# A change to a kernel

A Trainium2 kernel in raw Bass for eight cores. Each change is traced through the code before it is run; then its result is given, and at the end why.

## The inputs

The reference program's inputs, by name, type and shape, before any split over the cores:

~~~text
L0_attn_x: float32 [4, 1024, 128]
L0_attn_ln_w: float32 [128]
L0_attn_ln_b: float32 [128]
L0_attn_W_in: float32 [128, 512]
L0_attn_conv_w: float32 [256, 1, 4]
L0_attn_conv_b: float32 [256]
L0_attn_W_xproj: float32 [256, 136]
L0_attn_W_dt: float32 [8, 256]
L0_attn_b_dt: float32 [256]
L0_attn_A_log: float32 [256, 64]
L0_attn_D: float32 [256]
L0_attn_W_out: float32 [256, 128]
L0_ffn_wqkv: float32 [2, 128, 1536]
L0_ffn_q_scale: float32 [2, 64]
L0_ffn_k_scale: float32 [2, 64]
L0_ffn_wo: float32 [2, 512, 128]
L0_ffn_ln_g: float32 [2, 128]
L0_ffn_ln_b: float32 [2, 128]
L0_ffn_w1: float32 [2, 128, 682]
L0_ffn_b1: float32 [2, 682]
L0_ffn_w2: float32 [2, 341, 128]
L0_ffn_b2: float32 [2, 128]
L0_c: float32 [4, 128]
L0_wmod: float32 [128, 768]
~~~

## The kernel

This version passes the check below. Parts that the changes do not touch are left out, as marked.

~~~python
from contextlib import ExitStack
import numpy as np
import concourse.bass as bass
from concourse import mybir
F32 = mybir.dt.float32
BF16 = mybir.dt.bfloat16
ALU = mybir.AluOpType
ACT = mybir.ActivationFunctionType
AX = mybir.AxisListType.X
P = 128
BATCHES = 4
CORES = 8
PARTS = CORES // BATCHES
L = 1024
BANK = 512
NC2 = L // BANK
D = 128
HALVES = 2
DI = HALVES * P
NS = 64
TAPS = 4
RANK = D // 16
GRP = 32
NG = 2 * NS // GRP
LAYERS = 2
HEADS = 8
DH = 64
WIN = 64
PAIRS = HEADS // 2
INNER = HEADS * DH
HID = int(D * 4 * 2 / 3)
FB = 3
FROWS = [min(P, HID - P * f) for f in range(FB)]
OWN = 9 * WIN
REACH = LAYERS * (WIN + 2)
HALO = 4
LIVE = OWN + HALO
WARM = L - LIVE
OFF = L - OWN
LW = LIVE // NC2
KEPT = L - OWN
assert OWN - REACH + HALO >= KEPT and LIVE % NC2 == 0
AW = OWN + WIN
CW = AW // NC2
A0 = L - AW
NWIN = OWN // WIN
CWIN = CW // WIN
ATILES = AW // P
BLOCKS = 2 * PAIRS
STEPS = NC2 * BLOCKS
CCOLS = [(WIN - HALO, CW), (CW, AW)]
FCOLS = [(WIN, CW), (CW, AW)]
TILES = BANK // P
T_BLOCKS = 4
T_PAIRS = T_BLOCKS // 2
TURNED = T_BLOCKS * P
UPRIGHT = LIVE - TURNED
T0 = L - TURNED
ROWS_B = 4
EARLY = 320
STATES = 3
TURNS = 4
DA_BANK = 4
HT_BANK = 3
UP_BANK = 2
POOL_SERIES = 1
EPS = 1e-5
GELU = "gelu_and_others"
EXP = "exp_and_others"
LOG = "natural_log"
SILU = "silu_and_others"
LOG_EXP = "natural_log_exp_and_others"
LN2 = float(np.log(2.0))
NORM_SHIFT = 20
LN_SLACK = 2e-7
class Steps:
    def __init__(self, eng, sem):
        self.eng, self.sem, self.k = eng, sem, 0
    def done(self, inst):
        inst.then_inc(self.sem, 1)
        self.k += 1
        return self.k
    def wait(self, k=None):
        self.eng.wait_ge(self.sem, self.k if k is None else k)
FFN_IN_ATTN = {7: [("wo", 0, 0)], 8: [("dev", 0, 0)], 9: [("var", 0, 0)], 11: [("norm", 0, 0)]}
FFN_BETWEEN = [[("ag", 0, 0), ("wo", 1, 0), ("ag", 0, 1), ("ag", 0, 2), ("dev", 1, 0), ("w2", 0, 0), ("var", 1, 0)],
               [("ag", 0, 0), ("wo", 1, 0), ("ag", 0, 1), ("dev", 1, 0), ("ag", 0, 2), ("var", 1, 0), ("w2", 0, 0)]]
FFN_IN_PROJ = {0: [("norm", 1, 0)], 1: [("ag", 1, 0)], 3: [("ag", 1, 1)], 4: [("ag", 1, 2)], 6: [("w2", 1, 0)]}
VALUES_AT = {8: (0, 1), 9: (2,), 10: (3,), 11: (4,)}
ACT_NORM_AT = {8: 0, 11: 1, 12: 2}
DVE_NORM_AT = {9: (0, 1), 10: (2, 3), 11: (4,), 12: (5,)}
QUERY_NORMS_AT = 12
INV_AT = (13, 14, 15, 16)
LATE_INV_AT = {1: range(0, 4)}
PREPARE_AT = range(11, 17)
WO_BANKS = (5, 4)
W2_BANKS = (3, 5)
def row_banks(ch, f, last):
    return (0, 1) if f == 1 and (ch == 0 or last) else (6, 7)
VECS = {"ln_w": 1, "ln_b": 1, "c": 1, "flag": 1, "conv_b": HALVES, "D": HALVES, "qk": 4 * LAYERS,
        "ln_g": LAYERS, "ln_b2": LAYERS, "b2": LAYERS, "b1": 2 * FB * LAYERS}
def adaln_block(nc, x, vecs, W_in, conv_w, W_xproj, W_dt, A_log, W_out, wqkv, wo, w1, w2, wmod,
                k_ident, k_centre, k_heads, k_spread, k_mask, k_tables, out):
    b_rows = nc.dram_tensor("b_rows", (NS, L), F32, kind="Internal").ap()
    c_rows = nc.dram_tensor("c_rows", (NS, UPRIGHT), F32, kind="Internal").ap()
    with ExitStack() as ctx:
        def sb(name, shape, dt=F32):
            return ctx.enter_context(nc.sbuf_tensor(name, shape, dt))
        def sem(name):
            return ctx.enter_context(nc.semaphore(name))
        ps = ctx.enter_context(nc.psum_tensor("ps", [P, 8, BANK], F32))
        def banks(first, n=NC2, rows=slice(0, P)):
            return ps[rows, first:first + n, :].rearrange("p a b -> p (a b)")
# ... lines 114 to 140 left out
        ARENA = 35700
        arena = sb("arena", [P, ARENA])
        used = [0]
        def carve(n):
            a = arena[:, used[0]:used[0] + n]
            used[0] += n
            assert used[0] <= ARENA, used[0]
            return a
        def carve3(a, n):
            return carve(a * n).rearrange("p (a n) -> p a n", a=a)
# ... lines 151 to 159 left out
        A = carve3(HALVES, NS)
# ... lines 161 to 163 left out
        diagD = carve3(HALVES, P)
        C_cols = carve3(T_BLOCKS, NS)
        C_up = carve3(NS, UPRIGHT)
        B_row = [carve(L) for _ in range(ROWS_B)]
# ... lines 168 to 171 left out
        du = carve3(HALVES, L)
        dBu = [carve3(HALVES, L) for _ in range(2)] + [u]
        hst_all = carve(STATES * HALVES * LIVE)
        hst = [hst_all[:, k * HALVES * LIVE:(k + 1) * HALVES * LIVE].rearrange("p (a n) -> p a n", a=HALVES)
               for k in range(STATES)]
        bc = carve(L)
        wmod_s = hst_all[:, 0:6 * D]
        convw = hst_all[:, 6 * D:6 * D + P * TAPS]
        dtr = lnB[0:RANK + 1, :]
        spY, spL = dBu[0], dBu[1]
        spT = hst_all[:, 6 * D + P * TAPS:6 * D + P * TAPS + HALVES * L].rearrange("p (a n) -> p a n", a=HALVES)
        LN_TILES = ((P, TILES), (P, TILES), (WIN, CWIN))
        N_SCALED = 6
        def decay(m):
            return banks(DA_BANK + NC2 * m)
        def pair_of(k):
            return slice(2 * k, 2 * k + 2)
        def layer_weights(take):
            return {"qkv": take(3 * INNER), "rot": take(2 * INNER), "o": take(PAIRS * D), "1": take(2 * HID),
                    "2": take(FB * D), "tables": take(4 * AW)}
# ... lines 192 to 194 left out
        def take_first(n):
            taken[0] += n
            return first_weights[:, taken[0] - n:taken[0]]
# ... lines 198 to 216 left out
        nrest = carve(CW)
        nparts = carve(CW // 2).bitcast(BF16)
        nmax = carve3(2, PAIRS)
        qinv = carve3(NWIN + 1, PAIRS)
        ssum = carve3(2, PAIRS)
        srec = carve3(2, PAIRS)
        fdev, fsq = lnB[:, 0:CW], lnB[:, BANK:BANK + CW]
        names = """consts_in mod_in mamba_in attn_in silu_c mod_ps mod_sb consts_ok prep_ok a_ok
            x_in ln_dev ln_sq ln_var_ps ln_eps ln_rstd ln_bc ln_kept hres_ok xn_ok xi_ps conv_ok xc_ps z_ps u_ok zs_ok
            dtr_ps dtr_ok bc_ps bc_ok b_out c_out c_in dt_ps sp_abs sp_y series_ok sp_ok du_ok
            ct_ps ct_ok dbu_ok dbp_ok tail_ok da_ok h_ok hc_ok y_acc ht_ps ht_ok yt_acc y_up silu_z gated gated_t back_ps gated_up
            mix_ps x1_ok batch_ok
            ident16_ok qbd_ok w0_in w1_in w0_ok w1_ok hs_ok v_ps v_ok v_moved qk_ps sq_ok ss_ps halves_ok raw_ok
            norm_log norm_exp norm_min norm_hi norm_rest norm_mid norm_ok inv_ps qcol_ps q_ok k_ok
            sim_ps max_ok exp_ok sum_ok rsum_ok prob_ok pt_ps pt_ok o_ps o_act o_dve wo_ps attn_ok fs_ok
            f_dev f_sq f_kept f_var f_eps f_rstd f_bc f_norm f_in ag_ps g_ok ff_ok w2_ps f_out
            end_ok stored
            vec_step act_step pool_step pool_series marks""".split()
        s = {n: sem(n) for n in names}
        b_in = [sem(f"b_in{k}") for k in range(ROWS_B)]
# ... lines 237 to 245 left out
        def layer_loads(l):
            full = (FB - 1) * P
            return [(w_qkv[l], wqkv[l]), (tables[l], k_tables),
                    (w_o[l], wo[l].rearrange("(a p) n -> p a n", p=P)), (w_1[l], w1[l]),
                    (w_2[l][:, 0:FB - 1, :], w2[l, 0:full].rearrange("(a p) n -> p a n", p=P)),
                    (w_2[l][0:FROWS[-1], FB - 1, :], w2[l, full:HID])]
        N_LOADS = len(layer_loads(0))
        weights_in, weights_ok = [s["w0_in"], s["w1_in"]], [s["w0_ok"], s["w1_ok"]]
        def head_halves(w):
            return w[:, 0:2 * INNER].rearrange("p (h a d) -> p h a d", a=2, d=DH // 2)
        def table(act, name):
            act.sem_inc(s["marks"], 1)
            act.preload_act_table_set(name)
        block = ctx.enter_context(nc.Block())
        @block.sync
        def _(sp):
            for dst, src in norm_loads:
                sp.dma_start(dst, src).then_inc(s["x_in"], 16)
            for dst, src in mod_loads:
                sp.dma_start(dst, src).then_inc(s["mod_in"], 16)
            for dst, src in mamba_loads:
                sp.dma_start(dst, src).then_inc(s["mamba_in"], 16)
            for dst, src in layer_loads(0):
                sp.dma_start(dst, src).then_inc(weights_in[0], 16)
            sp.dma_start(heads[:], k_heads).then_inc(s["consts_in"], 16)
            def b_load(G):
                sp.dma_start(B_row[G % ROWS_B], b_rows[G:G + 1].broadcast_to([P, L])).then_inc(b_in[G % ROWS_B], 16)
            sp.wait_ge(s["bc_ok"], NC2)
            sp.dma_start(b_rows, bc[0:NS]).then_inc(s["b_out"], 16)
            sp.dma_start(c_rows, bc[NS:2 * NS, WARM:T0]).then_inc(s["c_out"], 16)
            sp.wait_ge(s["b_out"], 16)
            for G in range(2):
                b_load(G)
            sp.wait_ge(s["c_out"], 16)
            sp.dma_start(C_up, c_rows.unsqueeze(0).broadcast_to([P, NS, UPRIGHT])).then_inc(s["c_in"], 16)
            for G in range(2, ROWS_B):
                b_load(G)
            for G in range(ROWS_B, NS):
                sp.wait_ge(s["dbu_ok"], HALVES + G - ROWS_B)
                if G > ROWS_B:
                    sp.wait_ge(s["dbp_ok"], HALVES * (G - ROWS_B))
                b_load(G)
            sp.wait_ge(s["batch_ok"], NC2)
            for dst, src in layer_loads(1):
                sp.dma_start(dst, src).then_inc(weights_in[1], 16)
            for l in range(LAYERS):
                sp.wait_ge(s["v_ok"], ATILES * (l + 1) + 2)
                sp.dma_start(vtok[0:WIN, 1:NWIN:2, :], vtok[WIN:P, 0:NWIN - 1:2, :]).then_inc(s["v_moved"], 16)
                sp.dma_start(vtok[WIN:P, 1:NWIN:2, :], vtok[0:WIN, 2:NWIN:2, :]).then_inc(s["v_moved"], 16)
            for ch, (c0, c1) in enumerate(FCOLS):
                sp.wait_ge(s["end_ok"], ch + 1)
                sp.dma_start(out[:, c0 - WIN:c1 - WIN], xT[:, A0 + c0:A0 + c1]).then_inc(s["stored"], 16)
            sp.wait_ge(s["stored"], 16 * NC2)
        @block.tensor
        def _(pe):
            def variances(bank, squares, t0, width, tiles):
                for t in range(tiles):
                    mm = pe.matmul(ps[0:width, bank, t:t + 1], squares[:, t0 + t * width:t0 + (t + 1) * width],
                                   mean_col[:], start=True, stop=True)
                return mm
            def on_all_rows(bank, ch, width, tiles):
                for t in range(tiles):
                    mm = pe.matmul(ps[:, bank, t * width:(t + 1) * width],
                                   rstd[0:width, ch, t:t + 1].broadcast_to([width, P]), ident[0:width, 0:width],
                                   start=True, stop=True)
                return mm
            def deviations(src, waits):
                for ch in range(NC2):
                    pe.wait_ge(*waits[ch])
                    x_ch = src(ch)
                    pe.matmul(ps[:, 4 + ch, 0:x_ch.shape[1]], centre[:], x_ch, start=True, stop=True)\
                        .then_inc(s["ln_dev"], 1)
            def ln_variances(q):
                for ch in range(NC2):
                    pe.wait_ge(s["ln_sq"], NC2 * q + ch + 1)
                    variances(6 + ch, lnB, ch * BANK, *LN_TILES[q]).then_inc(s["ln_var_ps"], 1)
            def ln_roots(q):
                for ch in range(NC2):
                    pe.wait_ge(s["ln_rstd"], NC2 * q + ch + 1)
                    on_all_rows(6 + ch, ch, *LN_TILES[q]).then_inc(s["ln_bc"], 1)
            def chunk(ap, ch, width=BANK, first=0):
                return ap[:, first + ch * width:first + (ch + 1) * width]
            for name in ("ss_ps", "pt_ps", "o_ps"):
# ... lines 329 to 350 left out
            for m in (1, 0):
                pe.wait_ge(s["u_ok"], HALVES - m)
                for ch in range(NC2):
                    mm = pe.matmul(ps[0:RANK, 2 + ch, :], w_x[:, m, 0:RANK], chunk(u[:, m, :], ch),
                                   start=(m == 1), stop=(m == 0), skip_group_check=True)
            mm.then_inc(s["dtr_ps"], 1)
            def bc_rows(ch):
                for m in range(HALVES):
                    mm = pe.matmul(ps[:, 4 + ch, :], w_x[:, m, RANK:], chunk(u[:, m, :], ch),
                                   start=(m == 0), stop=(m == HALVES - 1))
                mm.then_inc(s["bc_ps"], 1)
            def step_rows(m):
                for ch in range(NC2):
                    mm = pe.matmul(ps[:, 2 - 2 * m + ch, :], w_dt[0:RANK + 1, m * P:(m + 1) * P], chunk(dtr, ch),
                                   start=True, stop=True)
                mm.then_inc(s["dt_ps"], 1)
            pe.wait_ge(s["ln_kept"], NC2 * 2)
            bc_rows(0)
            pe.wait_ge(s["dtr_ok"], 1)
            step_rows(0)
            bc_rows(1)
# ... lines 372 to 378 left out
            mm.then_inc(s["z_ps"], 1)
            pe.wait_ge(s["bc_ok"], NC2)
            for m in range(HALVES):
                mm = pe.matmul(ps[:, 4, m * UPRIGHT:(m + 1) * UPRIGHT], w_in[:, DI + m * P:DI + (m + 1) * P],
                               xn[:, TAPS - 1 + WARM:TAPS - 1 + T0], start=(m == 0), stop=True, skip_group_check=True)
            mm.then_inc(s["z_ps"], 1)
            for b in range(T_BLOCKS):
                for m in range(HALVES):
                    mm = pe.matmul(ps[:, 5, b * NS:(b + 1) * NS], u[:, m, T0 + b * P:T0 + (b + 1) * P],
                                   w_x[:, m, RANK + NS:], start=(b == 0 and m == 0), stop=(m == HALVES - 1),
                                   skip_group_check=True)
            mm.then_inc(s["ct_ps"], 1)
            pe.wait_ge(s["du_ok"], HALVES)
            for b in range(T_BLOCKS):
                for m in range(HALVES):
                    pe.matmul(ps[:, b // 2, b % 2 * DI + m * P:b % 2 * DI + (m + 1) * P],
                              u[:, m, T0 + b * P:T0 + (b + 1) * P], diagD[:, m, :],
                              start=(b % 2 == 0 and m == 0), stop=False, skip_group_check=True)
            for m in range(HALVES):
                mm = pe.matmul(ps[:, UP_BANK, m * UPRIGHT:(m + 1) * UPRIGHT], diagD[:, m, :], u[:, m, WARM:T0],
                               start=(m == 0), stop=False, skip_group_check=True)
            mm.then_inc(s["y_acc"], 1)
            def turn_pair(G, k):
                bank = ps[:, HT_BANK if G < NS - 1 or k == 0 else 6, :]
                pe.wait_ge(s["h_ok"], HALVES * (G + 1))
                if G or k:
                    if G < NS - 1 or k == 0:
                        pe.wait_ge(s["ht_ok"], T_PAIRS * G + k)
                for b in range(2):
                    for m in range(HALVES):
                        tokens = slice(UPRIGHT + (2 * k + b) * P, UPRIGHT + (2 * k + b + 1) * P)
                        mm = pe.transpose(bank[:, b * DI + m * P:b * DI + (m + 1) * P], hst[G % STATES][:, m, tokens],
                                          ident[:])
                mm.then_inc(s["ht_ps"], 1)
            def sum_pair(G, k):
                pe.wait_ge(s["ht_ok"], T_PAIRS * G + k + 1)
                pe.matmul(ps[:, k, :], ident[:], turned_C[(T_PAIRS * G + k) % TURNS], start=False, stop=False,
                          skip_group_check=True).then_inc(s["yt_acc"], 1)
            def sum_upright(G):
                pe.wait_ge(s["hc_ok"], G + 1)
                pe.matmul(ps[:, UP_BANK, 0:HALVES * UPRIGHT], ident[:], up_C[G % 2].rearrange("p a n -> p (a n)"),
                          start=False, stop=False, skip_group_check=True).then_inc(s["y_up"], 1)
            for G in range(NS):
                turn_pair(G, 0)
                if G:
                    sum_pair(G - 1, 1)
                    sum_upright(G - 1)
                turn_pair(G, 1)
                sum_pair(G, 0)
            sum_pair(NS - 1, 1)
# ... lines 429 to 449 left out
            def project(l, st):
                ch, j = st // BLOCKS, st % BLOCKS
                c0, c1 = CCOLS[ch]
                col = (j % 2) * INNER + (j // 2) * P
                if j == 0:
                    pe.wait_ge(s["hs_ok"], NC2 * l + ch + 1)
                pe.wait_ge(s["halves_ok"], STEPS * l + st + 1)
                pe.matmul(ps[:, st % 2, 0:c1 - c0], w_qkv[l][:, col:col + P], hs[:, c0:c1], start=True, stop=True)
                pe.matmul(ps[:, 2 + st % 2, 0:c1 - c0], w_rot[l][:, col:col + P], hs[:, c0:c1],
                          start=True, stop=True).then_inc(s["qk_ps"], 1)
            def values(l, t):
                n = ATILES * l + t
                pe.wait_ge(s["v_ok"], n + 1)
                pe.matmul(ps[:, 6 + n % 2, :], hs[:, t * P:(t + 1) * P], w_qkv[l][:, 2 * INNER:],
                          start=True, stop=True).then_inc(s["v_ps"], 1)
            def norms(l, st):
                ch, j = st // BLOCKS, st % BLOCKS
                pe.wait_ge(s["sq_ok"], STEPS * l + st + 3)
                width = CCOLS[ch][1] - CCOLS[ch][0]
                pe.matmul(ps[0:3 * GRP, 4 + ch, 0:width], heads[:, j, :], qsq[:, st % 2, 0:width],
                          start=(j == 0), stop=(j == BLOCKS - 1)).then_inc(s["ss_ps"], 1)
            def query_norms(l, ch):
                pe.wait_ge(s["norm_min"], NC2 * l + ch + 1)
                c0 = CCOLS[ch][0]
                for w in range(max(ch * CWIN, 1), (ch + 1) * CWIN):
                    cols = slice(w * WIN - c0, (w + 1) * WIN - c0)
                    for h in range(2):
                        mm = pe.matmul(ps[h * DH:(h + 1) * DH, 4 + ch, w % CWIN * PAIRS:(w % CWIN + 1) * PAIRS],
                                       ninv[0:2 * BLOCKS, cols], ident[0:2 * BLOCKS, h:2 * BLOCKS:4],
                                       start=True, stop=True)
                mm.then_inc(s["qcol_ps"], 1)
            def inverse(l, f):
                ch, hp = f // PAIRS, f % PAIRS
                pe.wait_ge(s["norm_ok"], NC2 * l + ch + 1)
                if f > 1:
                    pe.wait_ge(s["k_ok"], NC2 * PAIRS * l + f)
                else:
                    pe.wait_ge(s["v_ok"], ATILES * (l + 1) + 2)
                width = CCOLS[ch][1] - CCOLS[ch][0]
                pe.matmul(ps[:, 6 + f % 2, 0:width], unhead[0:3 * GRP, 2 * hp + 1, :], nparts[0:3 * GRP, 0:width],
                          start=True, stop=True).then_inc(s["inv_ps"], 1)
            def scores(l, w):
                n = NWIN * l + w
                pe.wait_ge(s["exp_ok"], n + 1)
                if (w + 1) % CWIN in (0, 1):
                    pe.wait_ge(s["k_ok"], PAIRS * (NC2 * l + (w + 1) // CWIN + 1) + 1)
                pe.matmul(ps[:, n % 2, :], ident16[:], mask[:, min(w, 1), :], start=True, stop=False,
                          skip_group_check=True)
                for hp in range(PAIRS):
                    mm = pe.matmul(ps[:, n % 2, hp * P:(hp + 1) * P], qbd[:, hp, w + 1, :],
                                   kT[:, hp, w * WIN:(w + 2) * WIN], start=False, stop=True, skip_group_check=True)
                mm.then_inc(s["sim_ps"], 1)
            def turn(l, w):
                n = NWIN * l + w
                pe.wait_ge(s["prob_ok"], n + 3)
                pe.wait_ge(s["pt_ok"], n + 1)
                for hp in range(PAIRS):
                    mm = pe.transpose(ps[:, 2 + n % 2, hp * P:(hp + 1) * P], pr[:, n % 2, hp * P:(hp + 1) * P], ident[:])
                mm.then_inc(s["pt_ps"], 1)
            def weigh(l, w):
                n = NWIN * l + w
                pe.wait_ge(s["pt_ok"], n + 3)
                if w % 2:
                    pe.wait_ge(s["v_moved"], 32 * (l + 1))
                for half in ("o_act", "o_dve"):
                    pe.wait_ge(s[half], n + 1)
                for hp in range(PAIRS):
                    mm = pe.matmul(ps[:, 4, hp * P:(hp + 1) * P], vtok[:, w, hp * P:(hp + 1) * P],
                                   pT[:, n % 2, hp * P:(hp + 1) * P], start=True, stop=True)
                mm.then_inc(s["o_ps"], 1)
            def ffn(l, what, ch, f):
                K = NC2 * l + ch
# ... lines 522 to 532 left out
                if what == "dev":
                    pe.wait_ge(s["fs_ok"], K + 1)
                    if ch:
                        pe.wait_ge(s["f_in"], K)
                    pe.matmul(ps[:, 5, 0:width], centre[:], fs[:, c0:c1], start=True, stop=True).then_inc(s["f_dev"], 1)
                if what == "var":
                    pe.wait_ge(s["f_sq"], K + 1)
# ... lines 540 to 544 left out
                if what == "ag":
# ... lines 546 to 555 left out
                    pe.matmul(ps[0:rows, g_bank, 0:width], w_1[l][:, HID + o:HID + o + rows], fin[:, c0:c1],
                              start=True, stop=True).then_inc(s["ag_ps"], 1)
                if what == "w2":
                    for k, rows in enumerate(FROWS):
# ... lines 560 to 603 left out
        def _(act):
            own = Steps(act, s["act_step"])
            def ln_squares(q):
                width, tiles = LN_TILES[q]
                for ch in range(NC2):
                    act.wait_ge(s["ln_dev"], NC2 * q + ch + 1)
                    act.activation(lnB[:, ch * BANK:ch * BANK + width * tiles], ps[:, 4 + ch, 0:width * tiles],
                                   ACT.Square).then_inc(s["ln_sq"], 1)
            def ln_eps(q):
                width, tiles = LN_TILES[q]
                for ch in range(NC2):
                    act.wait_ge(s["ln_var_ps"], NC2 * q + ch + 1)
                    act.activation(ln_var[0:width, ch, 0:tiles], ps[0:width, 6 + ch, 0:tiles], ACT.Identity,
                                   bias=epsv[0:width, 0:1]).then_inc(s["ln_eps"], 1)
# ... lines 618 to 628 left out
            own.done(act.activation(A, A, ACT.Exp))
            own.wait()
            act.mul(A, A, -1.0).then_inc(s["a_ok"], 1)
            def rows_copy(ch):
                act.wait_ge(s["bc_ps"], ch + 1)
                act.copy(bc[:, ch * BANK:(ch + 1) * BANK], ps[:, 4 + ch, :]).then_inc(s["bc_ok"], 1)
            for m in range(HALVES):
                rows_copy(m)
                act.wait_ge(s["dt_ps"], m + 1)
                act.activation(spY[:, m, :], banks(2 - 2 * m), ACT.Abs).then_inc(s["sp_abs"], 1)
                act.wait_ge(s["sp_abs"], m + 1)
                act.activation(spY[:, m, :], spY[:, m, :], ACT.Exp, scale=-1.0).then_inc(s["sp_y"], 1)
            act.wait_ge(s["sp_y"], HALVES)
            table(act, LOG)
            for m in range(HALVES):
                act.activation(spL[:, m, :], spY[:, m, :], ACT.Ln, bias=epsv[:, 1:2]).then_inc(s["sp_ok"], 1)
            act.wait_ge(s["z_ps"], 1)
            act.copy(zt.rearrange("p a n -> p (a n)"), banks(6)).then_inc(s["zs_ok"], 1)
# ... lines 647 to 651 left out
            def decays(G, m):
                if G:
                    act.wait_ge(s["h_ok"], HALVES * (G - 1) + m + 1)
                act.activation(decay(m), steps[:, m, :], ACT.Exp, scale=A[:, m, G:G + 1]).then_inc(s["da_ok"], 1)
            def turned_outputs(G, k):
                n = T_PAIRS * G + k
                bank = ps[:, HT_BANK if G < NS - 1 or k == 0 else 6, :]
                act.wait_ge(s["ht_ps"], n + 1)
                if n >= TURNS:
                    act.wait_ge(s["yt_acc"], n - TURNS + 1)
                for b in range(2):
                    o = act.activation(turned_C[n % TURNS][:, b * DI:(b + 1) * DI], bank[:, b * DI:(b + 1) * DI], ACT.Copy,
                                       scale=C_cols[:, 2 * k + b, G:G + 1])
                o.then_inc(s["ht_ok"], 1)
# ... lines 666 to 688 left out
            def squares(l, st):
                n = STEPS * l + st
                act.wait_ge(s["qk_ps"], n + 1)
                act.wait_ge(s["ss_ps"], n + 1)
                width = CCOLS[st // BLOCKS][1] - CCOLS[st // BLOCKS][0]
                act.activation(qsq[:, st % 2, 0:width], ps[:, st % 2, 0:width], ACT.Square).then_inc(s["sq_ok"], 1)
            def value_copy(l, t):
                n = ATILES * l + t
                act.wait_ge(s["v_ps"], n + 1)
                act.copy(vtok[:, 2 * t, :], ps[:, 6 + n % 2, :]).then_inc(s["v_ok"], 1)
# ... lines 699 to 719 left out
            def exps(l, w):
                n = NWIN * l + w
                act.wait_ge(s["max_ok"], n + 1)
                act.wait_ge(s["prob_ok"], n + 1)
                for hp in range(PAIRS):
                    cols = slice(hp * P, (hp + 1) * P)
                    e = act.activation(ex[:, n % 2, cols], ps[:, n % 2, cols], ACT.Exp, bias=nmax[:, n % 2, hp:hp + 1],
                                       scale=qinv[:, w + 1, hp:hp + 1])
                e.then_inc(s["exp_ok"], 1)
            def turned(l, w):
                n = NWIN * l + w
                act.wait_ge(s["pt_ps"], n + 3)
                act.wait_ge(s["o_ps"], n + 1)
                act.copy(pT[:, n % 2, :], ps[:, 2 + n % 2, :]).then_inc(s["pt_ok"], 1)
            def head_out(l, w):
                act.wait_ge(s["o_ps"], NWIN * l + w + 3)
                act.copy(oT[0:DH, :, w * WIN:(w + 1) * WIN],
                         ps[0:DH, 4, :].rearrange("p (a i) -> p a i", i=P)[:, :, 0:WIN]).then_inc(s["o_act"], 1)
            def ffn(l, what, ch, f):
                K = NC2 * l + ch
# ... lines 740 to 755 left out
            def prepare_weights(l, part):
                if part == 0:
                    act.wait_ge(weights_in[l], 16 * N_LOADS)
                if part < 2:
                    act.copy(head_halves(w_rot[l])[:, :, part, :], head_halves(w_qkv[l])[:, :, 1 - part, :])\
                        .then_inc(weights_ok[l], 1)
                else:
                    t = part - 2
                    act.activation(tables[l][:, t, :], tables[l][:, t, :], ACT.Copy, scale=qv[:, l, t:t + 1])\
                        .then_inc(weights_ok[l], 1)
# ... lines 766 to 806 left out
        def _(dve):
            own = Steps(dve, s["vec_step"])
            def ln_cols(q, ch):
                width, tiles = LN_TILES[q]
                return slice(ch * BANK, ch * BANK + width * tiles)
            def ln_keep(q):
                width, tiles = LN_TILES[q]
                for ch in range(NC2):
                    dve.wait_ge(s["ln_sq"], NC2 * q + ch + 1)
                    dve.tensor_copy(lnA[:, ln_cols(q, ch)], ps[:, 4 + ch, 0:width * tiles]).then_inc(s["ln_kept"], 1)
            def ln_end(q, dst, scale, shift, inc, off=0, chunks=range(NC2)):
                width, tiles = LN_TILES[q]
                n = width * tiles
                for ch in chunks:
# ... lines 821 to 823 left out
                    own.done(dve.tensor_tensor(lnA[:, cols], lnA[:, cols], ps[:, 6 + ch, 0:n], ALU.mult))
                    own.wait()
                    part = dst[:, ch * n:(ch + 1) * n]
                    if ch == 0 and off:
                        own.done(dve.tensor_scalar(part, lnA[:, cols], scale, shift, ALU.mult, ALU.add))
                        own.wait()
                        dve.tensor_scalar(part[:, 0:off], part[:, 0:off], at["flag"], None, ALU.mult).then_inc(s[inc], 1)
                    else:
# ... lines 832 to 842 left out
            for j in range(2):
                one = mod[:, 1 + 3 * j:2 + 3 * j]
                own.done(dve.tensor_scalar(one, one, 1.0, None, ALU.add))
            own.wait()
            ln_end(0, hres, mod[:, 1:2], mod[:, 0:1], "hres_ok")
            for j in range(2):
                g = mod[:, 2 + 3 * j:3 + 3 * j]
                own.done(dve.tensor_scalar(gtmp[:, j, 0:1], g, -1.0, None, ALU.mult))
                own.wait()
                own.done(dve.tensor_tensor(gtmp[:, j, 0:1], gtmp[:, j, 0:1], g, ALU.max))
                own.done(dve.tensor_scalar(gtmp[:, j, 1:2], g, 0.0, 2.0, ALU.is_ge, ALU.mult))
                own.wait()
                own.done(dve.tensor_scalar(gtmp[:, j, 0:1], gtmp[:, j, 0:1], 0.25, None, ALU.max))
                own.wait()
                own.done(dve.scalar_tensor_tensor(gate[:, j:j + 1], gtmp[:, j, 1:2], -1.0, gtmp[:, j, 0:1],
                                                  ALU.add, ALU.mult))
            own.wait()
            dve.wait_ge(s["mamba_in"], 16 * len(mamba_loads))
            cw = convw.rearrange("p (d k) -> p k d", k=TAPS)
            for k in range(TAPS):
                dve.tensor_tensor(w_taps[:, k, :], w_in[:, 0:P], cw[:, k, :], ALU.mult)
            for m in range(HALVES):
                own.done(dve.tensor_scalar(diagD[:, m, :], ident[:], at["D"][:, m:m + 1], None, ALU.mult))
            own.wait()
            dve.sem_inc(s["prep_ok"], 1)
            dve.tensor_copy(ident16[:], ident[:]).then_inc(s["ident16_ok"], 1)
# ... lines 869 to 873 left out
            for k in range(1, TAPS):
                own.wait()
                last = dve.scalar_tensor_tensor(conv[:, k:], xi[:, 0:L - k], conv_cols[:, TAPS - 1 - k:TAPS - k],
                                                conv[:, k:], ALU.mult, ALU.add)
# ... lines 878 to 881 left out
            own.done(dve.memset(dtr, 1.0))
            own.wait()
            dve.wait_ge(s["dtr_ps"], 1)
            dve.tensor_copy(dtr[0:RANK], banks(2, rows=slice(0, RANK))).then_inc(s["dtr_ok"], 1)
            def series(m):
                y, t = spY[:, m, :], spT[:, m, :]
                dve.wait_ge(s["sp_y"], m + 1)
                own.done(dve.tensor_scalar(t, y, -0.25, 1.0 / 3.0, ALU.mult, ALU.add))
                own.wait()
                own.done(dve.tensor_tensor(t, t, y, ALU.mult))
                own.wait()
                own.done(dve.scalar_tensor_tensor(t, t, -0.5, y, ALU.add, ALU.mult))
                own.wait()
                own.done(dve.scalar_tensor_tensor(t, t, 1.0, y, ALU.add, ALU.mult))
            def step_sizes(m):
                t = spT[:, m, :]
                dve.wait_ge(s["sp_ok"], m + 1)
                if m == POOL_SERIES:
                    dve.wait_ge(s["series_ok"], 1)
                    own.done(dve.scalar_tensor_tensor(t, t, 1.0, spY[:, m, :], ALU.add, ALU.mult))
                    own.wait()
                own.done(dve.scalar_tensor_tensor(t, spL[:, m, :], -LN_SLACK, t, ALU.add, ALU.max))
                own.wait()
                raw = banks(2 - 2 * m)
                dve.scalar_tensor_tensor(delta_w[:, m, :], raw[:, 0:WARM], 0.0, t[:, 0:WARM], ALU.max, ALU.add)
                own.done(dve.scalar_tensor_tensor(steps[:, m, WARM:], raw[:, WARM:], 0.0, t[:, WARM:], ALU.max, ALU.add))
            def tails(m):
                last = WARM - 1
                dve.memset(steps[:, m, last:WARM], 0.0)
                dve.tensor_tensor_scan(steps[:, m, last - 1::-1], epsv[:, 1:2].broadcast_to([P, last]),
                                       delta_w[:, m, last:0:-1], 0.0, ALU.mult, ALU.add).then_inc(s["tail_ok"], 1)
            def step_inputs(m):
                for d, first, last in ((delta_w[:, m, :], 0, WARM), (steps[:, m, WARM:OFF], WARM, OFF)):
                    dve.scalar_tensor_tensor(du[:, m, first:last], d, at["flag"], u[:, m, first:last], ALU.mult, ALU.mult)
                dve.tensor_tensor(du[:, m, OFF:], steps[:, m, OFF:], u[:, m, OFF:], ALU.mult).then_inc(s["du_ok"], 1)
            series(0)
            own.wait()
            for m in range(HALVES):
                step_sizes(m)
                own.wait()
                tails(m)
                step_inputs(m)
            dve.wait_ge(s["du_ok"], HALVES)
            dve.wait_ge(b_in[0], 16)
            for m in range(HALVES):
                dve.tensor_tensor(dBu[0][:, m, :], du[:, m, :], B_row[0], ALU.mult).then_inc(s["dbu_ok"], 1)
            def early(G):
                dve.wait_ge(b_in[G % ROWS_B], 16 * (G // ROWS_B + 1))
                if G == 2:
                    dve.wait_ge(s["y_acc"], 1)
                row = B_row[G % ROWS_B][:, 0:EARLY].unsqueeze(1).broadcast_to([P, HALVES, EARLY])
                dve.tensor_tensor(dBu[G % 3][:, :, 0:EARLY], du[:, :, 0:EARLY], row, ALU.mult).then_inc(s["dbu_ok"], 1)
            def reduce(G, m):
                dve.wait_ge(s["dbu_ok"], HALVES + G)
                if G:
                    dve.wait_ge(s["dbp_ok"], HALVES * (G - 1) + m + 1)
                dve.wait_ge(s["da_ok"], HALVES * G + m + 1)
                warm = dBu[G % 3][:, m, 0:WARM]
                return own.done(dve.scalar_tensor_tensor(warm, decay(m)[:, 0:WARM], 1.0, warm, ALU.mult, ALU.mult,
                                                         accum_out=start[:, G % 2, m:m + 1]))
            def scan(G, m, summed):
                own.wait(summed)
                if G >= STATES:
                    dve.wait_ge(s["ht_ps"], T_PAIRS * (G - STATES + 1))
                    dve.wait_ge(s["hc_ok"], G - STATES + 1)
                dve.tensor_tensor_scan(hst[G % STATES][:, m, :], decay(m)[:, WARM:], dBu[G % 3][:, m, WARM:],
                                       start[:, G % 2, m:m + 1], ALU.mult, ALU.add).then_inc(s["h_ok"], 1)
            early(1)
            for G in range(NS):
                summed = reduce(G, 0)
                if G + 2 < NS:
                    early(G + 2)
                scan(G, 0, summed)
                summed = reduce(G, 1)
                scan(G, 1, summed)
            for k in range(T_PAIRS):
                dve.wait_ge(s["silu_z"], 1)
                dve.wait_ge(s["yt_acc"], T_PAIRS * (NS - 1) + k + 1)
                dve.tensor_tensor(gated_t[:, pair_of(k), :].rearrange("p a n -> p (a n)"), ps[:, k, :],
                                  zt[:, pair_of(k), :].rearrange("p a n -> p (a n)"), ALU.mult).then_inc(s["gated_t"], 1)
            dve.wait_ge(s["silu_z"], 2)
            dve.wait_ge(s["y_up"], NS)
            dve.tensor_tensor(zs[:, :, 0:UPRIGHT], ps[:, UP_BANK, 0:HALVES * UPRIGHT].rearrange("p (a n) -> p a n", a=HALVES),
                              zs[:, :, 0:UPRIGHT], ALU.mult).then_inc(s["gated_up"], 1)
            dve.wait_ge(s["back_ps"], 2)
            dve.wait_ge(s["gated"], 1)
# ... lines 968 to 979 left out
            def shift(ch):
                c0, c1 = ch * CW, (ch + 1) * CW
                dve.tensor_copy(hs[0:DH, c0:c1], hf[0:DH, c0:c1])
                c0 = max(c0, 1)
                dve.tensor_copy(hs[DH:P, c0:c1], hf[DH:P, c0 - 1:c1 - 1]).then_inc(s["hs_ok"], 1)
# ... lines 985 to 998 left out
            def norm_piece(l, ch, k):
# ... lines 1000 to 1005 left out
                if k == 1:
                    own.wait()
                    own.done(dve.tensor_tensor(t, t, y, ALU.mult))
                if k == 2:
                    own.wait()
                    own.done(dve.scalar_tensor_tensor(y, t, -3.0, y, ALU.add, ALU.mult))
                if k == 3:
                    own.wait()
                    dve.tensor_scalar(y, y, -0.5, 1e12, ALU.mult, ALU.min).then_inc(s["norm_min"], 1)
                if k == 4:
                    dve.wait_ge(s["norm_hi"], K + 1)
# ... lines 1017 to 1022 left out
            def second_head(l, st):
                ch, j = st // BLOCKS, st % BLOCKS
                q0, (c0, c1) = FCOLS[ch][0], CCOLS[ch]
                rows, win = slice(DH, P), "p (w i) -> p w i"
                dve.wait_ge(s["qbd_ok"], 1)
                dve.wait_ge(s["halves_ok"], STEPS * l + st + 3)
                dve.tensor_tensor(qbd[rows, j // 2, q0 // WIN:c1 // WIN, WIN:],
                                  qcos[rows, st % 2, q0 - c0:c1 - c0].rearrange(win, i=WIN),
                                  qsin[rows, st % 2, q0 - c0:c1 - c0].rearrange(win, i=WIN), ALU.add).then_inc(s["q_ok"], 1)
            def query_norms(l, ch):
                dve.wait_ge(s["qcol_ps"], NC2 * l + ch + 1)
                w0, w1 = max(ch * CWIN, 1), (ch + 1) * CWIN
                own.done(dve.tensor_copy(qinv[:, w0:w1, :], ps[:, 4 + ch, (w0 - ch * CWIN) * PAIRS:CWIN * PAIRS]
                                         .rearrange("p (w a) -> p w a", a=PAIRS)))
            def scaled(l, f):
                ch, hp = f // PAIRS, f % PAIRS
                c0, c1 = CCOLS[ch]
                dve.wait_ge(s["inv_ps"], NC2 * PAIRS * l + f + 1)
                dve.wait_ge(s["raw_ok"], STEPS * l + ch * BLOCKS + 2 * hp + 4)
                kk = kT[:, hp, c0:c1]
                dve.tensor_tensor(kk, kk, ps[:, 6 + f % 2, 0:c1 - c0], ALU.mult).then_inc(s["k_ok"], 1)
            def row_max(l, w):
                n = NWIN * l + w
                dve.wait_ge(s["sim_ps"], n + 1)
                m = nmax[:, n % 2, :]
                own.done(dve.tensor_reduce(m, ps[:, n % 2, :].rearrange("p (a j) -> p a j", j=P), AX, ALU.max,
                                           negate=True))
                own.wait()
                dve.tensor_tensor(m, m, qinv[:, w + 1, :], ALU.mult).then_inc(s["max_ok"], 1)
            def row_sum(l, w):
                n = NWIN * l + w
                dve.wait_ge(s["exp_ok"], n + 3)
                dve.tensor_reduce(ssum[:, n % 2, :], ex[:, n % 2, :].rearrange("p (a j) -> p a j", j=P),
                                  AX, ALU.add).then_inc(s["sum_ok"], 1)
            def row_rec(l, w):
                n = NWIN * l + w
                dve.wait_ge(s["sum_ok"], n + 1)
                dve.wait_ge(s["prob_ok"], n + 1)
                dve.reciprocal(srec[:, n % 2, :], ssum[:, n % 2, :]).then_inc(s["rsum_ok"], 1)
            def head_out(l, w):
                dve.wait_ge(s["o_ps"], NWIN * l + w + 3)
                dve.tensor_copy(oT[DH:P, :, w * WIN:(w + 1) * WIN],
                                ps[DH:P, 4, :].rearrange("p (a i) -> p a i", i=P)[:, :, WIN:]).then_inc(s["o_dve"], 1)
            def ffn(l, what, ch, f):
                K = NC2 * l + ch
# ... lines 1068 to 1155 left out
        def _(pool):
            def layer_norm(q):
                width, tiles = LN_TILES[q]
                for ch in range(NC2):
                    pool.wait_ge(s["ln_eps"], NC2 * q + ch + 1)
                    pool.tensor_tensor(rstd[0:width, ch, 0:tiles], ln_var[0:width, ch, 0:tiles],
                                       minus_half[0:width, 0:1].broadcast_to([width, tiles]), ALU.pow)\
                        .then_inc(s["ln_rstd"], 1)
# ... lines 1164 to 1179 left out
            own = Steps(pool, s["pool_series"])
            pool.wait_ge(s["sp_y"], POOL_SERIES + 1)
            own.done(pool.tensor_scalar(t, y, -0.25, 1.0 / 3.0, ALU.mult, ALU.add))
            own.wait()
            own.done(pool.tensor_tensor(t, t, y, ALU.mult))
            own.wait()
            own.done(pool.tensor_scalar(t, t, 1.0, -0.5, ALU.mult, ALU.add))
            own.wait()
            pool.tensor_tensor(t, t, y, ALU.mult).then_inc(s["series_ok"], 1)
            def inject(G):
                pool.wait_ge(b_in[G % ROWS_B], 16 * (G // ROWS_B + 1))
                for m in range(HALVES):
                    if G >= 3:
                        pool.wait_ge(s["h_ok"], HALVES * (G - 3) + m + 1)
                    pool.tensor_tensor(dBu[G % 3][:, m, EARLY:], du[:, m, EARLY:], B_row[G % ROWS_B][:, EARLY:], ALU.mult)\
                        .then_inc(s["dbp_ok"], 1)
            def upright_outputs(G):
                pool.wait_ge(s["h_ok"], HALVES * (G + 1))
                if G >= 2:
                    pool.wait_ge(s["y_up"], G - 1)
                row = C_up[:, G, :].unsqueeze(1).broadcast_to([P, HALVES, UPRIGHT])
                pool.tensor_tensor(up_C[G % 2], hst[G % STATES][:, :, 0:UPRIGHT], row, ALU.mult).then_inc(s["hc_ok"], 1)
            pool.wait_ge(s["series_ok"], 1)
            pool.wait_ge(s["du_ok"], HALVES)
            inject(1)
            pool.wait_ge(s["y_acc"], 1)
            inject(2)
            pool.wait_ge(s["c_in"], 16)
            for G in range(NS):
                upright_outputs(G)
                if G + 3 < NS:
                    inject(G + 3)
            pool.wait_ge(s["hc_ok"], NS)
            pool.memset(kT[:, :, 0:WIN - HALO], 0.0)
            pool.memset(qbd, 0.0).then_inc(s["qbd_ok"], 1)
# ... lines 1215 to 1232 left out
            def probs(l, w):
                n = NWIN * l + w
                pool.wait_ge(s["rsum_ok"], n + 1)
                pool.wait_ge(s["pt_ps"], n + 1)
                pool.tensor_tensor(pr[:, n % 2, :].rearrange("p (a j) -> p a j", j=P),
                                   ex[:, n % 2, :].rearrange("p (a j) -> p a j", j=P),
                                   srec[:, n % 2, :].unsqueeze(2).broadcast_to([P, PAIRS, P]),
                                   ALU.mult).then_inc(s["prob_ok"], 1)
            def ffn(l, what, ch, f):
                K = NC2 * l + ch
                width = FCOLS[ch][1] - FCOLS[ch][0]
                if what == "var":
                    tiles = width // WIN
                    pool.wait_ge(s["f_eps"], K + 1)
                    pool.tensor_tensor(rstd[0:WIN, ch, 0:tiles], ln_var[0:WIN, ch, 0:tiles],
                                       minus_half[0:WIN, 0:1].broadcast_to([WIN, tiles]), ALU.pow)\
                        .then_inc(s["f_rstd"], 1)
# ... lines 1250 to 1266 left out
def columns(v):
    return np.ascontiguousarray(v.reshape(-1, P).T)
def packed_vectors(a, batch, part):
    half = DH // 2
    qk = []
    for l in range(LAYERS):
        for name in ("L0_ffn_q_scale", "L0_ffn_k_scale"):
            v = a[name][l]
            qk += [np.tile(v, 2), np.tile(np.concatenate([v[half:], v[:half]]), 2)]
# ... lines 1276 to 1295 left out
    own = np.where(j <= i, np.float32(0), no)
# ... lines 1297 to 1314 left out
def kernel(**inputs):
# ... lines 1316 to 1324 left out
    for core in range(CORES):
# ... lines 1326 to 1333 left out
    args = [nc.dram_tensor(n, v.shape, mybir.dt.from_np(v.dtype), kind="ExternalInput").ap()
            for n, v in maps[0].items()]
    y = nc.dram_tensor("out_y", (D, OWN), F32, kind="ExternalOutput").ap()
# ... lines 1337 to 1339 left out
    for core in range(CORES):
# ... lines 1341 to 1348 left out
~~~

## The check

Each version is built for the chip and then run in the instruction-level simulator with its race detector on. The run must end, and the outputs must be finite and agree with the reference within bounds. A version can fail by a data race, a semaphore race, a deadlock, NaN or inf, wrong values, a read of memory that it has not written, or a refusal by the build. The simulator fills memory that was never written with NaN and refuses most reads of bytes that still belong to an earlier tile.

## Change 1, to the kernel above

~~~diff
--- before.py
+++ after.py
@@ -57,7 +57,7 @@
 UPRIGHT = LIVE - TURNED
 T0 = L - TURNED
 ROWS_B = 4
-EARLY = 320
+EARLY = (BANK - HALVES * UPRIGHT) // HALVES
 STATES = 3
 TURNS = 4
 DA_BANK = 4
@@ -178,6 +178,7 @@
         wmod_s = hst_all[:, 0:6 * D]
         convw = hst_all[:, 6 * D:6 * D + P * TAPS]
         dtr = lnB[0:RANK + 1, :]
+        du_ps = ps[:, UP_BANK, HALVES * UPRIGHT:HALVES * (UPRIGHT + EARLY)].rearrange("p (a n) -> p a n", a=HALVES)
         spY, spL = dBu[0], dBu[1]
         spT = hst_all[:, 6 * D + P * TAPS:6 * D + P * TAPS + HALVES * L].rearrange("p (a n) -> p a n", a=HALVES)
         LN_TILES = ((P, TILES), (P, TILES), (WIN, CWIN))
@@ -223,7 +224,7 @@
         fdev, fsq = lnB[:, 0:CW], lnB[:, BANK:BANK + CW]
         names = """consts_in mod_in mamba_in attn_in silu_c mod_ps mod_sb consts_ok prep_ok a_ok
             x_in ln_dev ln_sq ln_var_ps ln_eps ln_rstd ln_bc ln_kept hres_ok xn_ok xi_ps conv_ok xc_ps z_ps u_ok zs_ok
-            dtr_ps dtr_ok bc_ps bc_ok b_out c_out c_in dt_ps sp_abs sp_y series_ok sp_ok du_ok
+            dtr_ps dtr_ok bc_ps bc_ok b_out c_out c_in dt_ps sp_abs sp_y series_ok sp_ok du_ok up_free up_acc
             ct_ps ct_ok dbu_ok dbp_ok tail_ok da_ok h_ok hc_ok y_acc ht_ps ht_ok yt_acc y_up silu_z gated gated_t back_ps gated_up
             mix_ps x1_ok batch_ok
             ident16_ok qbd_ok w0_in w1_in w0_ok w1_ok hs_ok v_ps v_ok v_moved qk_ps sq_ok ss_ps halves_ok raw_ok
@@ -281,9 +282,8 @@
             for G in range(2, ROWS_B):
                 b_load(G)
             for G in range(ROWS_B, NS):
-                sp.wait_ge(s["dbu_ok"], HALVES + G - ROWS_B)
-                if G > ROWS_B:
-                    sp.wait_ge(s["dbp_ok"], HALVES * (G - ROWS_B))
+                sp.wait_ge(s["dbu_ok"], G - ROWS_B + 1)
+                sp.wait_ge(s["dbp_ok"], HALVES * (G - ROWS_B + 1))
                 b_load(G)
             sp.wait_ge(s["batch_ok"], NC2)
             for dst, src in layer_loads(1):
@@ -388,15 +388,17 @@
                                    w_x[:, m, RANK + NS:], start=(b == 0 and m == 0), stop=(m == HALVES - 1),
                                    skip_group_check=True)
             mm.then_inc(s["ct_ps"], 1)
+            pe.wait_ge(s["up_free"], 1)
+            for m in range(HALVES):
+                mm = pe.matmul(ps[:, UP_BANK, m * UPRIGHT:(m + 1) * UPRIGHT], diagD[:, m, :], u[:, m, WARM:T0],
+                               start=(m == 0), stop=False, skip_group_check=True)
+            mm.then_inc(s["up_acc"], 1)
             pe.wait_ge(s["du_ok"], HALVES)
             for b in range(T_BLOCKS):
                 for m in range(HALVES):
-                    pe.matmul(ps[:, b // 2, b % 2 * DI + m * P:b % 2 * DI + (m + 1) * P],
-                              u[:, m, T0 + b * P:T0 + (b + 1) * P], diagD[:, m, :],
-                              start=(b % 2 == 0 and m == 0), stop=False, skip_group_check=True)
-            for m in range(HALVES):
-                mm = pe.matmul(ps[:, UP_BANK, m * UPRIGHT:(m + 1) * UPRIGHT], diagD[:, m, :], u[:, m, WARM:T0],
-                               start=(m == 0), stop=False, skip_group_check=True)
+                    mm = pe.matmul(ps[:, b // 2, b % 2 * DI + m * P:b % 2 * DI + (m + 1) * P],
+                                   u[:, m, T0 + b * P:T0 + (b + 1) * P], diagD[:, m, :],
+                                   start=(b % 2 == 0 and m == 0), stop=False, skip_group_check=True)
             mm.then_inc(s["y_acc"], 1)
             def turn_pair(G, k):
                 bank = ps[:, HT_BANK if G < NS - 1 or k == 0 else 6, :]
@@ -416,6 +418,7 @@
                           skip_group_check=True).then_inc(s["yt_acc"], 1)
             def sum_upright(G):
                 pe.wait_ge(s["hc_ok"], G + 1)
+                pe.wait_ge(s["dbu_ok"], min(G + 5, NS))
                 pe.matmul(ps[:, UP_BANK, 0:HALVES * UPRIGHT], ident[:], up_C[G % 2].rearrange("p a n -> p (a n)"),
                           start=False, stop=False, skip_group_check=True).then_inc(s["y_up"], 1)
             for G in range(NS):
@@ -905,6 +908,9 @@
                 raw = banks(2 - 2 * m)
                 dve.scalar_tensor_tensor(delta_w[:, m, :], raw[:, 0:WARM], 0.0, t[:, 0:WARM], ALU.max, ALU.add)
                 own.done(dve.scalar_tensor_tensor(steps[:, m, WARM:], raw[:, WARM:], 0.0, t[:, WARM:], ALU.max, ALU.add))
+                if m == 0:
+                    own.wait()
+                    dve.sem_inc(s["up_free"], 1)
             def tails(m):
                 last = WARM - 1
                 dve.memset(steps[:, m, last:WARM], 0.0)
@@ -918,23 +924,25 @@
             own.wait()
             for m in range(HALVES):
                 step_sizes(m)
-                own.wait()
+                if m:
+                    own.wait()
                 tails(m)
                 step_inputs(m)
             dve.wait_ge(s["du_ok"], HALVES)
-            dve.wait_ge(b_in[0], 16)
-            for m in range(HALVES):
-                dve.tensor_tensor(dBu[0][:, m, :], du[:, m, :], B_row[0], ALU.mult).then_inc(s["dbu_ok"], 1)
+            dve.wait_ge(s["up_acc"], 1)
+            own.done(dve.tensor_copy(du_ps, du[:, :, 0:EARLY]))
+            own.wait()
             def early(G):
                 dve.wait_ge(b_in[G % ROWS_B], 16 * (G // ROWS_B + 1))
                 if G == 2:
                     dve.wait_ge(s["y_acc"], 1)
+                if G > 4:
+                    dve.wait_ge(s["y_up"], G - 4)
                 row = B_row[G % ROWS_B][:, 0:EARLY].unsqueeze(1).broadcast_to([P, HALVES, EARLY])
-                dve.tensor_tensor(dBu[G % 3][:, :, 0:EARLY], du[:, :, 0:EARLY], row, ALU.mult).then_inc(s["dbu_ok"], 1)
+                dve.tensor_tensor(dBu[G % 3][:, :, 0:EARLY], du_ps, row, ALU.mult).then_inc(s["dbu_ok"], 1)
             def reduce(G, m):
-                dve.wait_ge(s["dbu_ok"], HALVES + G)
-                if G:
-                    dve.wait_ge(s["dbp_ok"], HALVES * (G - 1) + m + 1)
+                dve.wait_ge(s["dbu_ok"], G + 1)
+                dve.wait_ge(s["dbp_ok"], HALVES * G + m + 1)
                 dve.wait_ge(s["da_ok"], HALVES * G + m + 1)
                 warm = dBu[G % 3][:, m, 0:WARM]
                 return own.done(dve.scalar_tensor_tensor(warm, decay(m)[:, 0:WARM], 1.0, warm, ALU.mult, ALU.mult,
@@ -946,7 +954,8 @@
                     dve.wait_ge(s["hc_ok"], G - STATES + 1)
                 dve.tensor_tensor_scan(hst[G % STATES][:, m, :], decay(m)[:, WARM:], dBu[G % 3][:, m, WARM:],
                                        start[:, G % 2, m:m + 1], ALU.mult, ALU.add).then_inc(s["h_ok"], 1)
-            early(1)
+            for G in range(2):
+                early(G)
             for G in range(NS):
                 summed = reduce(G, 0)
                 if G + 2 < NS:
@@ -1201,7 +1210,8 @@
                 pool.tensor_tensor(up_C[G % 2], hst[G % STATES][:, :, 0:UPRIGHT], row, ALU.mult).then_inc(s["hc_ok"], 1)
             pool.wait_ge(s["series_ok"], 1)
             pool.wait_ge(s["du_ok"], HALVES)
-            inject(1)
+            for G in range(2):
+                inject(G)
             pool.wait_ge(s["y_acc"], 1)
             inject(2)
             pool.wait_ge(s["c_in"], 16)
~~~

### Trace

1. Hunks in diff order.
 - `EARLY` goes from 320 to (512 − 2·68)/2 = 188.
 - `du_ps` is a view of PSUM bank 2, columns 136 to 512, shape [128, 2, 188].
 - The semaphores `up_free` and `up_acc` are new.
 - SP: the `b_load` waits on `dbu_ok` and `dbp_ok` are recounted.
 - PE: the bank 2 seed matmuls move ahead of `du_ok`, behind `up_free`, and increment `up_acc`. `y_acc` moves to the last bank 0/1 matmul.
 - PE: `sum_upright` gains a `dbu_ok` wait.
 - DVE: `step_sizes(0)` ends with a wait and `up_free`, and the outer wait is kept for m = 1 only.
 - DVE: the full product of state 0 goes. `du` is copied to `du_ps`; `early` reads it and gains a `y_up` wait; `reduce` is recounted; `early(0)` and `early(1)` precede the loop.
 - Pool: `inject(0)` is added before `inject(1)`.

2. Constants: OWN = 576, LIVE = 580, WARM = 444, TURNED = 512, UPRIGHT = 68, T0 = 512. The accumulator `ps[:, UP_BANK, 0:136]` and `du_ps` at 136:512 are disjoint and fill the bank's 512 fp32 columns exactly. EARLY = 188 is below WARM = 444, so `early` writes 0:188, `inject` writes 188:1024, and the scan's columns 444: come from Pool alone.

3. May PE seed bank 2 at `up_free`? The bank held the raw step sizes for m = 0, since `banks(2 - 2 * m)` is banks 2 and 3. Its readers are ACT's `ACT.Abs`, which finishes before `sp_y` and hence before the `sp_ok` that `step_sizes(0)` waits for, and two DVE instructions. The `delta_w` one carries no increment; the `steps` one after it is `own.done`. DVE's queue is strict FIFO and the Trainium skill's VectorE page says the next operation does not start until the pipe empties, so the counted second one follows the first's reads. `own.wait()` precedes `dve.sem_inc(s["up_free"], 1)`, so this is not a bare sequencer increment racing the datapath. The earlier `dtr` use of bank 2 was read before `dtr_ok`, which precedes `step_rows(0)`. Closed.

4. Operands of the moved matmuls: `diagD` was completed by an `own.wait()` long before `up_free`, and `u` was waited for through `u_ok`. `u` is `dBu[2]`, overwritten by `early(2)` and `inject(2)` only after `y_acc`. `y_acc` now hangs on a later PE matmul, and matmuls complete in program order, so it covers the seed reads too. The bank 0/1 writes still wait for `du_ok` = 2, after the last read of raw for m = 1.

5. Removed wait in the m loop: for m = 0 the one inside `step_sizes` stands in the same place before `tails(0)`; for m = 1 `if m: own.wait()` remains. Nothing is lost.

6. The copy `dve.tensor_copy(du_ps, du[:, :, 0:EARLY])` waits for `du_ok` 2 and `up_acc` 1. It is an fp32 VectorE write of PSUM, which is legal. After `up_acc`, PE works in banks 0, 1 and 3 until `sum_upright(0)`. `own.wait()` precedes the first `early`, so the same-engine read is covered.

7. Do has_written bits damage the shared bank? The seed's `start=(m == 0)` clears the bank's bits; m = 0 sets 0:68 and m = 1 overwrites and sets 68:136. No later printed matmul of the state loop uses start in bank 2. The Trainium skill says VectorE writes neither set nor clear the bits, so the copy leaves the accumulator's bits set and `sum_upright` adds into 0:136 only. `du_ps` data stays. Closed.

8. Do PE writes and DVE reads of bank 2 collide? `sum_upright(G)` waits `dbu_ok` ≥ min(G+5, 64), and `early(G)` for G > 4 waits `y_up` ≥ G−4.
 - First: `early(0..4)` give 5, then `sum_upright(0)` runs and gives `y_up` 1, then `early(5)`, giving 6, then `sum_upright(1)`.
 - Middle: `early(30)` waits for 26, thus `sum_upright(25)` is done; `sum_upright(26)` waits for 31, thus `early(30)` is done.
 - Last: `early(63)` waits for 59, after `sum_upright(58)`; `sum_upright(59)` waits for 64. Numbers 60 to 63 also wait for 64, and no further `early` exists.
 Accesses alternate strictly. ACT touches banks 3 to 7 in the loop. The final DVE read waits for `y_up` 64.

9. Does the alternation deadlock? DVE blocks at `early(G+2)` within step G, with `h_ok` = 2G, needing `sum_upright(G−3)`.
 - That PE instruction needs `hc_ok` G−2, which is `upright_outputs(G−3)`, already required by `scan(G)`; and `dbu_ok` G+2, given by `early(G+1)` in step G−1.
 - Ahead of it on PE stand `turn_pair(G−2, 0)`, needing `h_ok` 2G−2, and `sum_pair(G−3, 1)`, needing `ht_ok` 2G−4.
 - For G = 3: `early(5)` needs `sum_upright(0)`, which needs `h_ok` 4, `ht_ok` 2, `hc_ok` 1 and `dbu_ok` 5. DVE has already given `h_ok` 6 and `dbu_ok` 5.

10. ACT must run `turned_outputs(G−3, 1)` before blocking in `decays(G+1, 0)`, which waits for `h_ok` 2G+1. The ACT loop that orders the two is not printed. The printed old waits already force `turned_outputs(G−3, 0)` by that point: `scan(G)` waits `ht_ps` 2(G−2), and `turn_pair(G−3, 1)` waits `ht_ok` 2(G−3)+1. Only a loop that put the second half of one state behind a decay four states later would fail. No printed line shows such an order.

11. Pool in the cycle: `reduce(G, 0)` needs `inject(G)`, which follows `upright_outputs(G−3)`, needing `h_ok` 2G−4 and `y_up` G−4. The latter is `sum_upright(G−5)`, which needs `dbu_ok` G, given in DVE step G−3. All lie in the past. At the start, `inject(0)` needs `b_in[0]`, loaded before the C rows; `inject(2)` needs `y_acc`, which waits only on earlier DVE work.

12. Counts. `early(G)` makes `dbu_ok` G+1, and `reduce` waits for G+1. `inject(G)` makes `dbp_ok` 2G+m+1, and `reduce` waits for that. `b_load(4)` waits `dbu_ok` 1 and `dbp_ok` 2, the two readers of `B_row[0]`; `b_load(63)` waits 60 and 120, the readers of state 59. Each slot has one load in flight on its own semaphore. Use of these two semaphores in omitted lines is not visible.

13. New Pool write of `dBu[0]`, which is `spY`: its readers are ACT's Exp and Ln (before `sp_ok`), DVE's `series(0)` and `step_sizes(1)` (before `du_ok`) and Pool's series (before `series_ok`). `inject(0)` follows waits on `series_ok` and `du_ok` 2. For reuse, `inject(3)` waits on `h_ok` of state 0, and `early(3)` at G = 1 follows `scan(0, 1)`, whose `own.wait(summed)` covers the in-place reduce. Closed.

14. Operand rules: `early` now takes one PSUM input and one SBUF input, which VectorE allows. Pool never touches `du_ps`. SBUF does not grow.

15. No fault was found. The riskiest new access is the DVE read of `du_ps` in the bank PE accumulates into; `pe.wait_ge(s["dbu_ok"], min(G + 5, NS))` and `dve.wait_ge(s["y_up"], G - 4)` close it. The remaining doubt is the unprinted ACT loop order. The forecast is a pass.

Verdict before the run: it passes the check (chance of passing: 88 in 100).

### Result

The version passed the check. It also gave the right result on a Trainium2 chip.

## Why change 1 passed

A near version failed with a data race:

~~~text
PsumBankConflict: PSUM bank conflict (core 0): PE WRITE(ps) and the earlier DVE READ(ps) both use PSUM bank 2, partitions 0-31, and nothing orders them: the earlier instruction is DVE instruction #81 and engine PE is only synchronized with DVE instructions through #79.
Prior Instruction I-3793 : DVE TensorTensor wait:S[b_in0]>=32 out=[dt.float32@arena_set+26539:[[35700, 128], [1024, 2], [1, 188]]] in=[dt.float32@ps_set+1160:[[4096, 128], [1, 376]], dt.float32@arena_set+13359:[[35700, 128], [0, 2], [1, 188]]] op=AluOpType.mult  update:S[dbu_ok]++1
[cut]
~~~

From that version to this one:

~~~diff
--- before.py
+++ after.py
@@ -419,4 +419,5 @@
             def sum_upright(G):
                 pe.wait_ge(s["hc_ok"], G + 1)
+                pe.wait_ge(s["dbu_ok"], min(G + 5, NS))
                 pe.matmul(ps[:, UP_BANK, 0:HALVES * UPRIGHT], ident[:], up_C[G % 2].rearrange("p a n -> p (a n)"),
                           start=False, stop=False, skip_group_check=True).then_inc(s["y_up"], 1)
@@ -936,4 +937,6 @@
                 if G == 2:
                     dve.wait_ge(s["y_acc"], 1)
+                if G > 4:
+                    dve.wait_ge(s["y_up"], G - 4)
                 row = B_row[G % ROWS_B][:, 0:EARLY].unsqueeze(1).broadcast_to([P, HALVES, EARLY])
                 dve.tensor_tensor(dBu[G % 3][:, :, 0:EARLY], du_ps, row, ALU.mult).then_inc(s["dbu_ok"], 1)
~~~

The riskiest spot is PSUM bank 2. `du_ps` occupies columns 136 to 511, beside the accumulator in 0 to 135. DVE reads it in every `early`, while PE adds into the same bank in `sum_upright`. Disjoint columns do not help: the PSUM skill page says to guard by bank and quadrant, not by address.

The near version lacked both new waits. Its message names a DVE read at `ps_set+1160` (2·512 + 136) behind `b_in0` ≥ 32, which is `early(4)`, DVE #81. The PE write is cut; likely it is `sum_upright(0)`. Before it, `turn_pair(1, 0)` waits for `h_ok` 4, given by `scan(1, 1)`. `reduce(2, 0)` and `early(4)` follow that scan, which fits PE being synchronized only through #79.

Now `pe.wait_ge(s["dbu_ok"], min(G + 5, NS))` makes `sum_upright(0)` wait for five `early` products, so #81 comes first. In the other direction `dve.wait_ge(s["y_up"], G - 4)` holds `early(5)` until that write is done. The two accesses then alternate up to `early(63)`. No run isolates either wait. Both simulator and chip passed.

The trace in hindsight. The forecast was right, and step 8 decided it: its counts 5, 31, 59 and 64 recount correctly, and it covers the bank on which the near version failed. Step 3 is false in "the next operation does not start until the pipe empties": the VectorE page adds that a next operation that is not held starts earlier. Its other ground, strict FIFO with the counted instruction second, remains. Step 11 is too narrow in saying that `y_acc` "waits only on earlier DVE work": on PE it also stands behind `pe.wait_ge(s["bc_ok"], NC2)`, which ACT counts. That wait is older than the change and does not depend on `y_acc`, so the step's conclusion holds. No other false step was found. Step 10 rested on the unprinted ACT loop, and step 12 left unseen uses of `dbu_ok` and `dbp_ok` open; the passing run settles that neither stops or races this version.

To carry over. When a VectorE operand moves into the unused columns of a PSUM bank that PE still accumulates into, count the waits in both directions between each read and each matmul, since disjoint columns do not prevent a bank conflict.
